# A change to a kernel

A Trainium2 kernel in raw Bass. Each change is traced through the code before it is run; then its result is given, and at the end why.

## The kernel

This version passes the check below. Parts that the changes do not touch are left out, as marked.

~~~python
from contextlib import ExitStack
import numpy as np
import concourse.bass as bass
from concourse import mybir
F32 = mybir.dt.float32
U8 = mybir.dt.uint8
ACT = mybir.ActivationFunctionType
ALU = mybir.AluOpType
AX = mybir.AxisListType
T, B, D = 112, 16, 256
N = T * B
S2, CD = 375, 192
GB = 4
G = B // GB
GT = GB * T
KP = 128
KW, KN = 125, 3
CR = CD // 2
# ... lines 19 to 21 left out
CLAMP = 10000.0
FMAX = float(np.finfo(np.float32).max)
class Signal:
    def __init__(self, sem, base=HEAD):
        self.sem, self.base = sem, base
    def at(self, n):
        return self.sem, self.base + n
    def advance(self, n):
        self.base += n
class Chain:
    def __init__(self, eng, signal):
        self.eng, self.counter, self.n, self.start = eng, signal, 0, 0
    def link(self, ins):
        ins.then_inc(self.counter.sem, 1)
        self.n += 1
        self.eng.wait_ge(*self.counter.at(self.start + self.n))
# ... lines 38 to 49 left out
class Core:
    def __init__(self, nc, ctx):
        self.nc, self.signals, self.tiles = nc, {}, 0
        self.X = ctx.enter_context(nc.sbuf_tensor("X", [T, B * D], F32))
        self.XT = ctx.enter_context(nc.sbuf_tensor("XT", [KP, 2, N], F32))
        self.ident = ctx.enter_context(nc.sbuf_tensor("ident", [KP, KP], F32))
        self.ps = ctx.enter_context(nc.psum_tensor("ps", [KP, 8, 512], F32))
        self.spark, self.sparks = ctx.enter_context(nc.sbuf_tensor("spark", [1, 64], F32)), 0
        for name in SIGNALS:
            self.signals[name] = Signal(ctx.enter_context(nc.semaphore(name)))
        for name in FROM_ZERO:
            self.signals[name] = Signal(ctx.enter_context(nc.semaphore(name)), 0)
    def tile(self, ctx, name, shape, dtype=F32):
        self.tiles += 1
        return ctx.enter_context(self.nc.sbuf_tensor(f"{name}_{self.tiles}", shape, dtype))
    def __getitem__(self, name):
        return self.signals[name]
    def advance(self, **events):
        for name, n in events.items():
            self.signals[name].advance(n)
    def table(self, act, fn):
        self.sparks += 1
        act.activation(self.spark[0:1, self.sparks:self.sparks + 1], self.spark[0:1, 0:1], fn)
    def x(self, b):
        return self.X[:, bass.ds(b * D, D)]
SIGNALS = ["vec_step", "act_step", "pool_step",
           "pack_in", "const_in", "ctx_in0", "ctx_in1", "exp_in0", "exp_in1", "toep_in0", "toep_in1",
           "x_in", "x_out", "stats_done", "rstd_done", "norm_done", "norm_tr", "norm_ev",
           "up_mm", "up_act", "up_used", "down_mm", "down_added",
           "lin_mm", "lin_act", "lin_vec",
           "rt_mm", "rt_ev", "rt_tr", "rt_lg", "gate_v", "gate_a", "gs_copied", "gt_tr", "gt_ev", "gb_mm", "gb_added",
           "rows_zeroed", "rg_const", "rg_chosen", "rg_counted", "rg_placed", "rg_in0", "rg_in1", "rg_out0",
           "rg_out1", "rg_turned", "rg_xT", "rg_up", "rg_hs", "rg_ut", "rg_first", "rg_hT", "rg_down", "rg_y",
# ... lines 83 to 89 stand in the diff
    total = layout["_total"]
    tile = k.tile(ctx, name, [KP, total], F32)
    def view(field, parts=None):
        off, p, cols = layout[field]
        return tile[0:(parts or p), off:off + cols]
    return tile, view
def chunks(ap, n):
    return ap.rearrange("p (k n) -> p k n", k=n)
def layer_norm(k, pack=None, keep=None, rms_w=None, source=None, plain=True, ahead=None,
               meanwhile=None):
    nc = k.nc
    src = source if source is not None else k.X
    with ExitStack() as ctx:
        sb = lambda n, s: k.tile(ctx, n, s, F32)
        st = sb("ln_st", [T, B * 6])
        mv = sb("ln_mv", [T, B * 2])
        rstd = sb("ln_rstd", [T, B])
        both = sb("ln_both", [T, B])
# ... lines 108 to 112 left out
        HB = B // 2
        stats, rdone, ndone, ntr, nev = (k[s] for s in ("stats_done", "rstd_done", "norm_done", "norm_tr",
                                                        "norm_ev"))
        with nc.Block(no_gpsimd_drain=True) as block:
            @block.sync
            def _(sp):
                if pack is not None:
                    tile, dram, total = pack
                    h = total // 2
                    sp.dma_start(tile[:, 0:h], dram[:, 0:h]).then_inc(k["pack_in"].sem, 16)
                    sp.dma_start(tile[:, h:total], dram[:, h:total]).then_inc(k["pack_in"].sem, 16)
                    if ahead is not None:
                        ahead(sp)
                    sp.wait_ge(*k["pack_in"].at(32))
            @block.vector
            def _(v):
                ch = Chain(v, k["vec_step"])
                ch.link(v.memset(half[:, :], -0.5))
                def moments(h):
                    cols = slice(h * HB, (h + 1) * HB)
# ... lines 133 to 138 left out
                    if plain:
                        v.tensor_scalar(tmp[:, cols], mv3[:, cols, 1], LN_EPS, None, ALU.add).then_inc(
                            stats.sem, 1)
                    else:
                        ch.link(v.tensor_tensor(both[:, cols], mv3[:, cols, 0], mv3[:, cols, 0], ALU.mult))
                        ch.link(v.tensor_tensor(both[:, cols], both[:, cols], mv3[:, cols, 1], ALU.add))
                        v.tensor_scalar(tmp[:, cols], both[:, cols], RMS_EPS, None, ALU.add).then_inc(stats.sem, 1)
                def second(h):
                    cols = slice(h * HB, (h + 1) * HB)
# ... lines 148 to 150 left out
                    v.tensor_scalar(tmp[:, cols], both[:, cols], RMS_EPS, None, ALU.add).then_inc(stats.sem, 1)
                scale = both if two_pows else rstd
                def normalise(h):
                    v.wait_ge(*rdone.at(h + 1 + (2 if two_pows else 0)))
                    if two_pows:
                        cols = slice(h * HB, (h + 1) * HB)
# ... lines 157 to 175 left out
            def _(g):
                for n in range(4 if two_pows else 2):
                    cols = slice(n % 2 * HB, (n % 2 + 1) * HB)
# ... lines 179 to 210 left out
        k.advance(pack_in=32 if pack is not None else 0, stats_done=4 if two_pows else 2,
                  rstd_done=4 if two_pows else 2, norm_done=B, norm_tr=B, norm_ev=B)
def feed_forward(k, name, dram, layout, experts, rows, hidden, gated, act_fn, gates=None, src=None):
    nc = k.nc
    src = k.XT if src is None else src
# ... lines 216 to 245 left out
        with nc.Block(no_gpsimd_drain=True) as block:
# ... lines 247 to 324 left out
        k.advance(up_mm=n * hidden, up_act=n * hidden, up_used=n * hidden if gated else 0, down_mm=n,
                  down_added=n * GB, exp_in0=16 * ((experts + 1) // 2), exp_in1=16 * (experts // 2))
# ... lines 327 to 329 left out
        sb = lambda n, s: k.tile(ctx, n, s, F32)
        lt = sb("rt_lt", [E, 2, GT])
        lg = sb("rt_lg_t", [T, B, E])
        ahead = sb("rt_ahead", [T, B, E])
        cmp = sb("rt_cmp", [T, B, E])
        ex = sb("rt_ex", [T, B, E])
        one = sb("rt_one", [T, B])
# ... lines 337 to 341 left out
        with nc.Block(no_gpsimd_drain=True) as block:
# ... lines 343 to 414 left out
        k.advance(rt_mm=G, rt_ev=G, rt_tr=G, rt_lg=G, gate_v=1, gate_a=1)
def add_second_biases(k, gates, n_g, b2, meanwhile=None):
# ... lines 417 to 420 left out
        with k.nc.Block(no_gpsimd_drain=True) as block:
# ... lines 422 to 439 left out
            def _(act):
                for q in range(B // 4):
                    act.wait_ge(*k["gt_tr"].at(q + 1))
                    act.activation(gT[:, 4 * q:4 * q + 4, :], chunks(k.ps[0:n_g, q, 0:4 * T], 4),
                                   ACT.Copy).then_inc(k["gt_ev"].sem, 1)
            @block.vector
            def _(v):
                v.tensor_copy(gs[:, :, :], g3).then_inc(k["gs_copied"].sem, 1)
                for b in range(0, B, 2):
                    v.wait_ge(*k["gb_mm"].at(b // 2 + 1))
                    v.tensor_tensor(k.X[:, b * D:(b + 2) * D], k.ps[0:T, 4 + b // 2 % 2, 0:2 * D],
                                    k.X[:, b * D:(b + 2) * D], ALU.add).then_inc(k["gb_added"].sem, 1)
        k.advance(gs_copied=1, gt_tr=B // 4, gt_ev=B // 4, gb_mm=B // 2, gb_added=B // 2)
def sub_ffn(k, ctx, name, packs, spec):
    lay, dram = packs[name]
    tile, p = pack_tile(k, ctx, name + "_pack", lay)
    gates = k.tile(ctx, name + "_gates", [T, spec["experts"] * B], F32)
    layer_norm(k, pack=(tile, dram, lay["_total"]))
# ... lines 458 to 460 left out
        E = lay["router"][2] // 2
# ... lines 462 to 469 left out
    E = len(logits)
    with ExitStack() as ctx:
        sb = lambda n, s: k.tile(ctx, n, s, F32)
# ... lines 473 to 476 left out
        with nc.Block(no_gpsimd_drain=True) as block:
# ... lines 478 to 497 left out
            def _(act):
                act.wait_ge(*k["gate_v"].at(1))
                act.activation(ex[:, :], ex[:, :], ACT.Exp).then_inc(k["gate_a"].sem, 1)
                act.wait_ge(*k["gt_tr"].at(1))
                act.activation(gT[:, :], k.ps[0:E, 4, 0:T], ACT.Copy).then_inc(k["gt_ev"].sem, 1)
            @block.tensor
            def _(pe):
                pe.wait_ge(*k["gate_v"].at(2))
                pe.transpose(k.ps[0:E, 4, 0:T], ex[:, :], k.ident[0:T, 0:T]).then_inc(k["gt_tr"].sem, 1)
                pe.wait_ge(*k["gt_ev"].at(1))
                pe.matmul(k.ps[0:T, 6, 0:D], gT[:, :], b2, start=True, stop=True).then_inc(k["gb_mm"].sem, 1)
        k.advance(gate_v=2, gate_a=1, gt_tr=1, gt_ev=1, gb_mm=1)
# ... lines 510 to 515 left out
KT = 128
# ... lines 517 to 530 left out
        sb = lambda n, sh: k.tile(ctx, n, sh, F32)
        earlier, ones = sb("earlier", [T, T]), sb("ones", [T, T])
# ... lines 533 to 538 left out
        two = sb("two", [T, B])
# ... lines 540 to 542 left out
        with nc.Block(no_gpsimd_drain=True) as block:
            @block.gpsimd
            def _(g):
                g.memset(ones[:, :], 1.0).then_inc(s["rg_const"].sem, 1)
                g.wait_ge(*s["rg_const"].at(1))
                g.affine_select(out=earlier[:, :], in_=ones[:, :], compare_op=ALU.is_gt, fill=0.0, base=0,
                                pattern=[[1, T]], channel_multiplier=-1).then_inc(s["rg_const"].sem, 1)
            @block.tensor
            def _(pe):
                pe.wait_ge(*s["rg_const"].at(2))
                pe.wait_ge(*s["rg_chosen"].at(1))
                pe.matmul(k.ps[0:T, 0, 0:E * B], earlier[:, :], flat(chosen), start=True, stop=True)
                pe.matmul(k.ps[0:T, 1, 0:E * B], ones[:, :], flat(chosen), start=True, stop=True).then_inc(
                    s["rg_counted"].sem, 1)
# ... lines 557 to 611 left out
        k.advance(rg_const=2, rg_chosen=1, rg_counted=1, rg_placed=1)
# ... lines 613 to 625 left out
    NT, total = route.tiles, layout["_total"]
    o1, o2, ob = (layout[f][0] for f in ("w1", "w2", "b1"))
    turned = (2 if gated else 1) * hidden
# ... lines 629 to 632 left out
        sb = lambda n, sh: k.tile(ctx, name + "_" + n, sh, F32)
# ... lines 634 to 637 left out
            first = sb("first", [KP, hidden, KT])
        y = sb("y", [KT, 2, D])
        x_in, y_out = [s["rg_in0"], s["rg_in1"]], [s["rg_out0"], s["rg_out1"]]
# ... lines 641 to 649 left out
        with nc.Block(no_gpsimd_drain=True) as block:
# ... lines 651 to 654 left out
                def store(t, u):
                    sp.wait_ge(*s["rg_y"].at(t + 1))
                    sp.dma_start(rows_out[bass.ds(t * KT, KT), :], y[:, u, :]).then_inc(y_out[u].sem, 16)
# ... lines 658 to 770 left out
        k.advance(rg_in0=16 * ((NT + 3) // 2), rg_in1=16 * ((NT + 2) // 2), rg_out0=16 * ((NT + 1) // 2),
                  rg_out1=16 * (NT // 2), rg_turned=NT + 1, rg_xT=NT + 1, rg_up=2 * NT, rg_hs=2 * NT,
                  rg_ut=2 * NT, rg_hT=NT, rg_first=NT if gated else 0, rg_down=NT, rg_y=NT)
# ... lines 774 to 779 left out
        with k.nc.Block(no_gpsimd_drain=True) as block:
# ... lines 781 to 799 left out
        k.advance(rg_added=B, **{f"rg_got{r}": 16 * PICKS * (B // ring) for r in range(ring)})
def sub_routed_ffn(k, ctx, name, packs, spec):
    E = spec["experts"]
    lay, dram = packs[name]
    tile, p = pack_tile(k, ctx, name + "_pack", lay)
# ... lines 805 to 814 left out
    layer_norm(k, pack=(tile, dram, lay["_total"]), keep=xn, ahead=load_experts)
# ... lines 816 to 819 left out
    k.advance(rg_put=16 * PICKS * B)
    with k.nc.Block(no_gpsimd_drain=True) as block:
        @block.tensor
        def _(pe):
            pe.wait_ge(*k["exp_in0"].at(16 * E))
    k.advance(exp_in0=16 * E)
    expert_tiles(k, route, name, weights, elay, k.rows_in, k.rows_out, spec["hidden"], spec["gated"], spec["act"])
    gather_results(k, route, name, k.rows_out)
def attention(k, name, pack, H, dh, self_attn=False, mask=False, clamp=False, head_mask=False):
    nc = k.nc
    HD = H * dh
    C = HD // KP
    HC = KP // dh
    OW = max(dh, 32)
    OH = KP // OW
    OC = H // OH
    kn, kw = (1, T) if self_attn else (KN, KW)
    keys = kn * kw
    kr = KP if self_attn else CR
    scale = float(dh) ** -0.5
    W = 4 if self_attn else 2
    UB = H // W
    U = 2 * UB
    TURNS = B // 2
    first_pass = mask or clamp
    wq, wk, wv, wo = (pack[n] for n in ("wq", "wk", "wv", "wo"))
    with ExitStack() as ctx:
        sb = lambda n, s, d=F32: k.tile(ctx, name + "_" + n, s, d)
        QT = sb("qT", [KP, C, N])
        src = sb("src", [KP, 2, 2, keys])
        KT = sb("kT", [KP, 2, C, keys])
        V = sb("v", [kw, 2, kn, H, OW])
        qm = sb("qm", [KP, 2, H, T])
        sa = sb("sa", [T, 2, 2, keys]) if first_pass else None
        P = sb("p", [T, 4, W, keys])
        PT = sb("pT", [kw, 2, kn, W, T])
        oT = sb("oT", [KP, 2, OC, T])
        mx = sb("mx", [T, 4, W])
        ng = sb("ng", [T, 4, W])
        rs = sb("rs", [T, 4, W])
        ri = sb("ri", [T, 4, W])
        mu8 = sb("mu8", [T, B * S2], U8) if mask else None
        mb = sb("mb", [T, 2, S2]) if mask else None
        s = k.signals
        ctx_in = [s["ctx_in0"], s["ctx_in1"]]
        sc_read = s["sc_read"] if first_pass else s["exp_done"]
# ... lines 866 to 893 left out
        order = list(places.values())
        SHARE, TURN, OUT = (2, 3, 4) if UB == 8 else (1, 2, 3)
        END = OUT + 1
        def stream(eng, step, before_loop=lambda i: None, after_loop=lambda: None):
# ... lines 898 to 907 left out
        def scores(n):
            if RING == 4:
                return k.ps[0:T, n % 4, 0:512].rearrange("p (j n) -> p j n", j=W)[:, :, 0:keys]
            return k.ps[0:T, 2 * (n % 2):2 * (n % 2) + 2, 0:keys]
# ... lines 912 to 917 left out
        def batch_of(i, n):
            return 2 * i + n // UB, (n // UB) % 2, n % UB
        with nc.Block(no_gpsimd_drain=True) as block:
# ... lines 921 to 924 left out
                                 .broadcast_to([T, B * S2])).then_inc(s["x_in"].sem, 16)
# ... lines 926 to 1000 left out
                        last.then_inc(s["wo_mm"].sem, 1)
# ... lines 1002 to 1015 left out
                        last.then_inc(s["sc_mm"].sem, 1)
# ... lines 1017 to 1025 left out
                        last.then_inc(s["pt_mm"].sem, 1)
# ... lines 1027 to 1040 left out
                        last.then_inc(s["pv_mm"].sem, 1)
# ... lines 1042 to 1082 left out
                        last.then_inc(s["exp_done"].sem, 1)
# ... lines 1084 to 1088 left out
                                       ACT.Copy).then_inc(s["pt_ev_a"].sem, 1)
# ... lines 1090 to 1094 left out
                            s["ot_ev"].sem, 1)
# ... lines 1096 to 1100 left out
            def _(v):
# ... lines 1102 to 1107 left out
                def spread_mask(b, u):
                    v.tensor_scalar(mb[:, u, :], mu8[:, bass.ds(b * S2, S2)], -1.0, FMAX, ALU.add,
                                    ALU.mult).then_inc(s["mask_done"].sem, 1)
# ... lines 1111 to 1121 left out
                def in_bank6(i, n, place, first, last_turn):
                    b, u, p = batch_of(i, n)
                    kind, c = places.get((p, place), (None, 0))
                    if kind == "V" and not (last_turn and n >= UB):
                        store_v(b + 1, 1 - u, c)
                    if kind == "O" and not (first and n < UB):
                        v.wait_ge(*s["wo_mm"].at(b))
                        v.tensor_tensor(k.x(b - 1), k.ps[0:T, 6, 0:D], k.x(b - 1), ALU.add).then_inc(
                            s["res_done"].sem, 1)
                        if "bo" in pack:
                            v.wait_ge(*s["res_done"].at(b))
                            ch.link(v.tensor_tensor(k.x(b - 1), pack["bo"][0:T, :], k.x(b - 1), ALU.add))
                def step(i, n, first, last_turn):
# ... lines 1135 to 1138 left out
                    if n < U:
                        v.wait_ge(*s["sc_mm"].at(i * U + n + 1))
                        at = scores(n)
                        r = n % 4
                        if first_pass:
                            v.wait_ge(*s["exp_done"].at(i * U + n - 1))
                            if clamp:
                                v.tensor_scalar(sa[:, n % 2, :, :], at, CLAMP / scale, -CLAMP / scale, ALU.min,
                                                ALU.max).then_inc(s["sc_read"].sem, 1)
                            else:
                                if p == 0:
                                    v.wait_ge(*s["mask_done"].at(b + 1))
                                v.scalar_tensor_tensor(
                                    sa[:, n % 2, :, :], at, scale,
                                    mb[:, u, :].unsqueeze(1).broadcast_to([T, 2, keys]), ALU.mult,
                                    ALU.add).then_inc(s["sc_read"].sem, 1)
                            v.wait_ge(*s["sc_read"].at(i * U + n + 1))
                            at = sa[:, n % 2, :, :]
                        ch.link(v.tensor_reduce(mx[:, r, :], at, AX.X, ALU.max))
                        v.tensor_scalar(ng[:, r, :], mx[:, r, :], -1.0 if mask else -scale, None,
                                        ALU.mult).then_inc(s["max_done"].sem, 1)
                    m = n - SHARE
                    if m < U and not (first and m < 0):
                        v.wait_ge(*s["exp_done"].at(i * U + m + 1))
# ... lines 1163 to 1175 left out
                        last.then_inc(s["prob_done"].sem, 1)
# ... lines 1177 to 1186 left out
                else:
                    v.memset(src[CR:CR + 1, :, :, :], 1.0).then_inc(s["ones_row"].sem, 1)
                if mask:
                    v.wait_ge(*s["x_in"].at(16))
                    spread_mask(0, 0)
                for j in range(kn):
                    store_v(0, 0, j)
                stream(v, step, lambda i: ch.turn(i - 1, per), lambda: ch.end(TURNS - 2))
                in_bank6(TURNS - 1, U + END - 1, "late", False, True)
                ch.close()
        units = TURNS * U
        k.advance(lin_mm=G * C, lin_act=G * C, x_in=16 if mask else 0, v_padded=1 if OW > dh else 0,
                  ones_row=0 if self_attn else 1)
        k.advance(xs_copied=B if self_attn else 0, kt_mm=B * C, kt_ev=B * C, v_mm=B * kn, v_ev=B * kn, qm_done=B,
                  sc_mm=units, sc_read=units if first_pass else 0, max_done=units, exp_done=units, prob_done=units,
                  pt_mm=units, pt_ev_a=units, pv_mm=units, ot_ev=B, wo_mm=B,
# ... lines 1203 to 1209 stand in the diff
    for f in ("wq", "wk", "wv"):
        pack[f] = chunks(pack[f], 2)
    heads_out = KP // max(spec["dh"], 32)
    pack["wo"] = chunks(pack["wo"], spec["H"] // heads_out)
    layer_norm(k, pack=(tile, dram, lay["_total"]))
    attention(k, name, pack, **spec)
ATTENTION = {
    "L0_xattn": dict(H=16, dh=16, clamp=True),
    "L1_xattn": dict(H=8, dh=64),
    "L2_xattn": dict(H=16, dh=16, mask=True),
    "L3_attn": dict(H=16, dh=16, self_attn=True, head_mask=True),
}
def head_rows(dh):
    return np.repeat(np.eye(KP // dh, dtype=np.float32), dh, axis=0)
def spread_heads(wo, H, dh):
    wide = np.zeros((H, max(dh, 32), wo.shape[1]), np.float32)
    wide[:, :dh] = wo.reshape(H, dh, -1)
    return wide.reshape(-1, wo.shape[1])
def with_bias_row(w, bias):
    out = np.zeros((CR + 1, 2, w.shape[1]), np.float32)
    out[:CR] = w.reshape(2, CR, -1).transpose(1, 0, 2)
    if bias is not None:
        out[CR, 1] = bias
    return out.reshape(CR + 1, -1)
def host_attention(name, a):
    w = {key[len(name) + 1:]: v for key, v in a.items() if key.startswith(name + "_")}
    spec = ATTENTION[name]
# ... lines 1237 to 1247 stand in the diff
    if "bo" in w:
        f["bo"] = on_rows(w["bo"])
    return {name: packed(f)}
def sub_l3_xattn(k, ctx, name, packs):
    nc = k.nc
    lay, dram = packs[name]
    tile, p = pack_tile(k, ctx, name + "_pack", lay)
    wq, wk, wv = (chunks(p(n), 2) for n in ("wq", "wk", "wv"))
    scale = float(D) ** -0.5
    s = k.signals
    sb = lambda n, sh: k.tile(ctx, name + "_" + n, sh, F32)
    src = sb("src", [CR + 1, 2, 2, S2])
    def bias_row(g):
        g.wait_ge(*s["rstd_done"].at(2))
        g.memset(src[CR:CR + 1, :, :, :], 1.0).then_inc(s["pool_step"].sem, 1)
        g.wait_ge(*s["pool_step"].at(1))
    layer_norm(k, pack=(tile, dram, lay["_total"]), meanwhile=bias_row)
    k.advance(pool_step=1)
    qT = sb("qT", [KP, 2, 2, T])
    KT = sb("kT", [KP, 2, 2, S2])
    V = sb("v", [KW, 2, KN, D])
    P = sb("p", [T, 2, S2])
    PT = sb("pT", [KW, 2, KN, T])
    mx, ng, rs, ri = (sb(n, [T, 2]) for n in ("mx", "ng", "rs", "ri"))
    ctx_in = [s["ctx_in0"], s["ctx_in1"]]
    TURNS = B // 2
    with nc.Block(no_gpsimd_drain=True) as block:
        @block.sync
        def _(sp):
            with sp.Fori(0, TURNS) as i:
                for u in range(2):
                    sp.wait_ge(*s["v_mm"].at((i * 2 + u - 1) * KN))
                    sp.dma_start(src[0:CR, u, :, :], k.aps["in_ctx"][bass.ds(i * 2 + u, 1), :, :, :]
                                 .rearrange("b p c n -> (b p) c n")).then_inc(ctx_in[u].sem, 16)
        @block.tensor
        def _(pe):
            with pe.Fori(0, TURNS) as i:
                for u in range(2):
                    b = i * 2 + u
                    pe.wait_ge(*ctx_in[u].at((i + 1) * 16))
# ... lines 1288 to 1293 left out
                    for c in range(2):
                        pe.wait_ge(*s["kt_ev"].at(b * 2 + c - 1))
                        for kc in range(2):
                            rows = CR + kc
# ... lines 1298 to 1300 left out
                    for j in range(KN):
                        pe.wait_ge(*s["v_ev"].at(b * KN + j - 1))
                        bank = 3 + (u * KN + j) % 2
                        for kc in range(2):
                            rows = CR + kc
# ... lines 1306 to 1308 left out
                for u in range(2):
# ... lines 1310 to 1312 left out
                    pe.wait_ge(*s["exp_done"].at(b - 1))
# ... lines 1314 to 1316 left out
                    last.then_inc(s["sc_mm"].sem, 1)
# ... lines 1318 to 1325 left out
                    last.then_inc(s["pt_mm"].sem, 1)
# ... lines 1327 to 1331 left out
                    last.then_inc(s["pv_mm"].sem, 1)
# ... lines 1333 to 1352 left out
                                   accum_out=rs[:, u:u + 1]).then_inc(s["exp_done"].sem, 1)
# ... lines 1354 to 1358 left out
                        s["pt_ev_a"].sem, 1)
# ... lines 1360 to 1376 left out
                        s["max_done"].sem, 1)
# ... lines 1378 to 1383 left out
                                           ALU.add).then_inc(s["res_done"].sem, 1)
# ... lines 1385 to 1393 left out
NCH = T // CH
GCH = GB * NCH
# ... lines 1396 to 1459 left out
def sub_l0_attn(k, ctx, name, packs):
# ... lines 1461 to 1591 left out
    with ExitStack() as mid:
        sb = lambda n, sh: k.tile(mid, name + "_" + n, sh, F32)
        BH, HV = B * 4, D // 4
# ... lines 1595 to 1619 left out
            def _(act):
                act.wait_ge(*s["p_a"].at(1))
                act.activation(sq[:, :], O[:, :], ACT.Square).then_inc(s["p_b"].sem, 1)
                act.activation(GV[:, :], GV[:, :], ACT.Silu).then_inc(s["p_b"].sem, 1)
            @block.gpsimd
            def _(g):
                g.wait_ge(*s["p_a"].at(2))
                g.tensor_tensor(rstd[:, :], var[:, :], half[:, :], ALU.pow).then_inc(s["p_c"].sem, 1)
# ... lines 1628 to 1656 left out
            def _(g):
                g.memset(KA[:, 1, :, :, :], 0.0)
                g.memset(PP[:, 1, :, :], 0.0).then_inc(s["p_h"].sem, 1)
# ... lines 1660 to 1796 left out
        def _(pe):
            with pe.Fori(0, G) as g:
                for c in range(C):
                    pe.wait_ge(*s["lin_act"].at(g * C + c - C + 1))
                    for kc in range(2):
                        last = pe.matmul(k.ps[:, c, 0:GT], w[:, kc, c * KP:(c + 1) * KP],
                                         k.XT[:, kc, bass.ds(g * GT, GT)], start=(kc == 0), stop=(kc == 1))
                    last.then_inc(s["lin_mm"].sem, 1)
        @block.scalar
        def _(act):
            k.table(act, fn)
            with act.Fori(0, G) as g:
                for c in range(C):
                    act.wait_ge(*s["lin_mm"].at(g * C + c + 1))
                    act.activation(dst[:, c, bass.ds(g * GT, GT)], k.ps[:, c, 0:GT], fn,
                                   bias=bias[:, c:c + 1] if bias is not None else 0.0).then_inc(
                                       s["lin_act"].sem, 1)
# ... lines 1814 to 1851 left out
                def _(sp):
                    sp.wait_ge(*rows_ready.at(2))
                    sp.dma_start(rows_dram[T:2 * T - 1, :], zero[0:T - 1, :]).then_inc(rows_out.sem, 16)
                    sp.dma_start(rows_dram[0:T, :], hT[:, :]).then_inc(rows_out.sem, 16)
                    sp.wait_ge(*rows_out.at(32))
                    load_toeplitz(sp, 0)
                    load_toeplitz(sp, 1)
# ... lines 1859 to 1966 left out
                def _(sp):
                    for q in range(2, NQ):
                        sp.wait_ge(*prod.at((q - 1) * per))
                        load_toeplitz(sp, q)
# ... lines 1971 to 2066 left out
        def step(i, n):
            for lag, part in parts:
                m = n - lag
                if isinstance(i, int) and not 0 <= 4 * i + m < B:
                    continue
                part(4 * i + m, m % 4)
# ... lines 2073 to 2083 left out
        def _(g):
            x3 = k.X[:, :].rearrange("p (b d) -> p b d", b=B)
            g.tensor_tensor(k.X[:, :], k.X[:, :], U[:, :], ALU.add).then_inc(s["pool_step"].sem, 1)
            g.wait_ge(*s["pool_step"].at(1))
            g.tensor_tensor(x3, x3, p("p2_b")[0:T, :].unsqueeze(1).broadcast_to([T, B, D]), ALU.add)
            g.drain()
# ... lines 2090 to 2197 left out
            def _(g):
                g.memset(k.spark[:, :], 0.0)
# ... lines 2200 to 2203 left out
            def _(v):
                raise_all(v, 0)
            @block.scalar
            def _(act):
                raise_all(act, 1)
            @block.tensor
            def _(pe):
                raise_all(pe, 2)
            @block.sync
            def _(sp):
                raise_all(sp, 3)
# ... lines 2215 to 2220 left out
            def _(v):
                v.memset(routed_zeros[:, :], 0.0).then_inc(k["vec_step"].sem, 1)
                v.wait_ge(*k["vec_step"].at(1))
            @block.scalar
            def _(act):
                act.wait_ge(*k["vec_step"].at(1))
                act.dma_start(k.rows_in.rearrange("(n p) d -> p n d", p=KT),
                              routed_zeros[:, :].unsqueeze(1).broadcast_to([KT, tiles, D])).then_inc(
                                  k["rows_zeroed"].sem, 16)
            @block.sync
            def _(sp):
                sp.dma_start(k.X[:, :].rearrange("t (b d) -> t b d", b=B),
                             aps["in_x"].rearrange("b t d -> t b d")).then_inc(k["x_in"].sem, 16)
                sp.wait_ge(*k["x_in"].at(16))
            @block.gpsimd
            def _(g):
                g.memset(k.ident[:, :], 0.0).then_inc(k["pool_step"].sem, 1)
                g.wait_ge(*k["pool_step"].at(1))
                g.affine_select(out=k.ident[:, :], in_=k.ident[:, :], compare_op=ALU.not_equal, fill=1.0, base=0,
                                pattern=[[-1, KP]], channel_multiplier=1).then_inc(k["pool_step"].sem, 1)
                g.wait_ge(*k["pool_step"].at(2))
# ... lines 2242 to 2254 left out
            def _(sp):
                sp.dma_start(aps["out"].rearrange("b t d -> t b d"),
                             k.X[:, :].rearrange("t (b d) -> t b d", b=B)).then_inc(k["x_out"].sem, 16)
                sp.wait_ge(*k["x_out"].at(16))
                sp.wait_ge(*k["rows_zeroed"].at(16))
def by_rows(w, rows=KP):
    return w.reshape(-1, rows, w.shape[1]).transpose(1, 0, 2).reshape(rows, -1)
# ... lines 2262 to 2323 left out
~~~

## The check

Each version is built for the chip and then run in the instruction-level simulator with its race detector on. The run must end, and the outputs must be finite and agree with the reference within bounds. A version can fail by a data race, a semaphore race, a deadlock, NaN or inf, wrong values, a read of memory that it has not written, or a refusal by the build. The simulator fills memory that was never written with NaN and refuses most reads of bytes that still belong to an earlier tile.

## Change 1, to the kernel above

~~~diff
--- before.py
+++ after.py
@@ -83,7 +83,7 @@
            "rg_added",
            "v_padded", "ones_row", "kt_mm", "kt_ev", "v_mm", "v_ev", "qm_done", "ctx_used", "xs_copied",
            "sc_mm", "sc_read", "max_done", "exp_done", "prob_done", "pt_mm", "pt_ev_a",
-           "pv_mm", "ot_ev", "wo_mm", "res_done", "mask_done",
+           "pv_mm", "ot_ev", "wo_mm", "res_done", "mask_done", "job_mm", "job_out", "ri_done",
            "p_a", "p_b", "p_c", "p_d", "p_e", "p_f", "p_g", "p_h", "p_i", "p_j", "p_k", "p_l"]
 FROM_ZERO = ["rg_put", "rg_got0", "rg_got1", "rg_got2", "rg_got3"]
 def pack_tile(k, ctx, name, layout):
@@ -1203,7 +1203,360 @@
                   res_done=B, mask_done=B if mask else 0)
         if not self_attn:
             k.advance(ctx_in0=TURNS * 16, ctx_in1=TURNS * 16)
+def context_attention(k, ctx, name, packs, H, dh, mask=False, clamp=False):
+    nc = k.nc
+    lay, dram = packs[name]
+    tile, p = pack_tile(k, ctx, name + "_pack", lay)
+    pack = {f: p(f) for f in lay if f != "_total"}
+    C = H * dh // KP
+    HD = H * dh
+    wq, wk, wv = (chunks(pack[f], 2) for f in ("wq", "wk", "wv"))
+    wo = chunks(pack["wo"], C)
+    R = max(dh, 32)
+    E = R // dh
+    UB = H // 2
+    U = 2 * UB
+    TURNS = B // 2
+    kr = CR
+    scale = float(dh) ** -0.5
+    first_pass = mask or clamp
+    OBUF = 512 // (C * T)
+    sb = lambda n, sh, d=F32: k.tile(ctx, name + "_" + n, sh, d)
+    src = sb("src", [KP, 2, 2, S2])
+    KT = sb("kT", [KP, 2, C, S2])
+    V = sb("v", [KW, 2, KN, HD // R, R + (E - 1) * dh])
+    qm = sb("qm", [KP, 2, E, C, T])
+    bqs = sb("bqs", [KP, E * C])
+    sa = sb("sa", [T, 2, 2, S2]) if first_pass else None
+    P = sb("p", [T, 4, 2, S2])
+    PT = sb("pT", [KW, 2, KN, 2, T])
+    oT = sb("oT", [KP, 2, C, T])
+    ng, rs, ri = (sb(n, [T, 4, 2]) for n in ("ng", "rs", "ri"))
+    mu8 = sb("mu8", [T, B * S2], U8) if mask else None
+    mb = sb("mb", [T, 2, S2]) if mask else None
+    s = k.signals
+    ctx_in = [s["ctx_in0"], s["ctx_in1"]]
+    sc_read = s["sc_read"] if clamp else s["max_done"] if mask else s["exp_done"]
+    job_mm, job_out = s["job_mm"], s["job_out"]
+    def load_context(sp, b, u):
+        sp.dma_start(src[0:CR, u, :, :], k.aps["in_ctx"][bass.ds(b, 1), :, :, :]
+                     .rearrange("b p c n -> (b p) c n")).then_inc(ctx_in[u].sem, 16)
+    def first_loads(sp):
+        for u in range(2):
+            load_context(sp, u, u)
+        if mask:
+            sp.dma_start(mu8[:, :], k.aps["in_mask"].rearrange("(a b) n -> a (b n)", a=1)
+                         .broadcast_to([T, B * S2])).then_inc(s["x_in"].sem, 16)
+    def constants(g):
+        ch = Chain(g, s["pool_step"])
+        g.wait_ge(*s["rstd_done"].at(2))
+        ch.link(g.memset(src[CR:CR + 1, :, :, :], 1.0))
+        if E > 1:
+            ch.link(g.memset(V[:, :, :, :, :], 0.0))
+        if "bq" in pack:
+            g.wait_ge(*s["pack_in"].at(32))
+            for e in range(E):
+                ch.link(g.tensor_tensor(bqs[:, e * C:(e + 1) * C], pack["bq"],
+                                        pack["qs"][:, e:e + 1].broadcast_to([KP, C]), ALU.mult))
+        constants.links = ch.n
+    layer_norm(k, pack=(tile, dram, lay["_total"]), ahead=first_loads, meanwhile=constants)
+    k.advance(pool_step=constants.links)
+    if UB == 8:
+        places = {(0, "a"): ("K", 0), (1, "b"): ("K", 1), (2, "a"): ("Q", 0), (4, "b"): ("O", 0),
+                  (5, "b"): ("V", 0), (6, "a"): ("V", 1), (7, "b"): ("V", 2)}
+        TURN, OUT = 3, 4
+    else:
+        places = {(0, "a"): ("K", 0), (0, "b"): ("K", 1), (1, "a"): ("K", 2), (1, "b"): ("K", 3),
+                  (2, "a"): ("Q", 0), (2, "b"): ("O", 0), (2, "c"): ("V", 0), (3, "b"): ("V", 1),
+                  (3, "c"): ("V", 2)}
+        TURN, OUT = 1, 2
+    order = list(places.values())
+    JN, J_OUT = len(order), order.index(("O", 0))
+    first_jobs = [what for what in order if what[0] != "O"]
+    J_Q, J_V = order.index(("Q", 0)), order.index(("V", KN - 1))
+    def job_count(b, j, opening=False, closing=False):
+        if opening:
+            return JN + j - (1 if j > J_OUT else 0)
+        if closing:
+            return b * JN + (JN - 1 if b < B else 0)
+        return b * JN + JN - 1 + j
+    def prepared(b, j):
+        if isinstance(b, int) and b == 0:
+            return JN - 1
+        return job_count(b - 1, j, opening=isinstance(b, int) and b == 1)
+    def place(i, n, at, first, last_turn):
+        b, u, p = batch_of(i, n)
+        if (p, at) not in places:
+            return None
+        kind, c = places[p, at]
+        opening, closing = first and n < UB, last_turn and n >= UB
+        if (kind == "O" and opening) or (kind != "O" and closing):
+            return None
+        return kind, c, b, u, job_count(b, order.index((kind, c)), opening, closing)
+    def batch_of(i, n):
+        return 2 * i + n // UB, (n // UB) % 2, n % UB
+    def stream(eng, step):
+        for n in range(U):
+            step(0, n, True, False)
+        with eng.Fori(1, TURNS - 1) as i:
+            for n in range(U):
+                step(i, n, False, False)
+        for n in range(U + OUT + 1):
+            step(TURNS - 1, n, False, True)
+    def heads(m):
+        if E == 1:
+            return [(m, j, 0) for j in range(2)]
+        c, e, sp = m // 4, m // 2 % 2, m % 2
+        return [(c, 2 * sp + j, e) for j in range(2)]
+    def scores(n):
+        return k.ps[0:T, 2 * (n % 2):2 * (n % 2) + 2, 0:S2]
+    turned = k.ps[0:KW, 4:6, :].rearrange("p b (c n) -> p (b c) n", c=2)[:, 0:KN, 0:2 * T]
+    def out_cols(u, c):
+        at = (u % OBUF) * C * T + c * T
+        return slice(at, at + T)
+    with nc.Block(no_gpsimd_drain=True) as block:
+        @block.sync
+        def _(sp):
+            for b in (2, 3):
+                sp.wait_ge(*job_mm.at(prepared(b - 2, J_V)))
+                load_context(sp, b, b % 2)
+            with sp.Fori(2, TURNS) as i:
+                for u in range(2):
+                    sp.wait_ge(*job_mm.at(prepared(i * 2 + u - 2, J_V)))
+                    load_context(sp, i * 2 + u, u)
+        @block.gpsimd
+        def _(g):
+            if "bo" in pack:
+                x3 = k.X[:, :].rearrange("p (b d) -> p b d", b=B)
+                g.tensor_tensor(x3, x3, pack["bo"][0:T, :].unsqueeze(1).broadcast_to([T, B, D]),
+                                ALU.add).then_inc(s["pool_step"].sem, 1)
+            with g.Fori(0, TURNS) as i:
+                for m in range(U):
+                    g.wait_ge(*s["ri_done"].at(i * U + m + 1))
+                    g.tensor_tensor(P[:, m % 4, :, :], P[:, m % 4, :, :],
+                                    ri[:, m % 4, :].unsqueeze(2).broadcast_to([T, 2, S2]),
+                                    ALU.mult).then_inc(s["prob_done"].sem, 1)
+        @block.tensor
+        def _(pe):
+            def project(kind, c, b, u, bank):
+                if kind == "K":
+                    if c == 0:
+                        pe.wait_ge(*ctx_in[u].at(8 * (b - u) + 16))
+                    for kc in range(2):
+                        last = pe.matmul(k.ps[:, bank, 0:S2], wk[0:kr, kc, c * KP:(c + 1) * KP],
+                                         src[0:kr, u, kc, :], start=(kc == 0), stop=(kc == 1))
+                elif kind == "Q":
+                    for c in range(C):
+                        for kc in range(2):
+                            last = pe.matmul(k.ps[:, bank, c * T:(c + 1) * T], wq[:, kc, c * KP:(c + 1) * KP],
+                                             k.XT[:, kc, bass.ds(b * T, T)], start=(kc == 0), stop=(kc == 1))
+                else:
+                    for kc in range(2):
+                        rows = kr + kc
+                        last = pe.matmul(k.ps[0:KW, bank, 0:HD], src[0:rows, u, kc, c * KW:(c + 1) * KW],
+                                         wv[0:rows, kc, :], start=(kc == 0), stop=(kc == 1))
+                last.then_inc(job_mm.sem, 1)
+            def job(i, n, at, first, last_turn):
+                what = place(i, n, at, first, last_turn)
+                if what is None:
+                    return
+                kind, c, b, u, count = what
+                pe.wait_ge(*job_out.at(count - 1))
+                if kind != "O":
+                    project(kind, c, b + 1, 1 - u, 6)
+                    return
+                pe.wait_ge(*s["ot_ev"].at(b))
+                for c in range(C):
+                    last = pe.matmul(k.ps[0:T, 6, 0:D], oT[:, 1 - u, c, :], wo[:, c, :], start=(c == 0),
+                                     stop=(c == C - 1))
+                last.then_inc(job_mm.sem, 1)
+            def step(i, n, first, last_turn):
+                if n < U and n % 2 == 0:
+                    b, u, p = batch_of(i, n)
+                    if p == 0:
+                        pe.wait_ge(*job_out.at(prepared(b, J_Q)))
+                    for q in (n, n + 1):
+                        pe.wait_ge(*sc_read.at(i * U + q - 1))
+                        for j, (c, strip, e) in enumerate(heads(q % UB)):
+                            rows = slice(strip * R, strip * R + R)
+                            last = pe.matmul(scores(q)[:, j, :], qm[rows, u, e, c, :], KT[rows, u, c, :],
+                                             start=True, stop=True)
+                        last.then_inc(s["sc_mm"].sem, 1)
+                job(i, n, "a", first, last_turn)
+                m = n - TURN
+                if m < U and not (first and m < 0):
+                    pe.wait_ge(*s["prob_done"].at(i * U + m + 1))
+                    pe.wait_ge(*s["pt_ev_a"].at(i * U + m))
+                    for kc in range(KN):
+                        for j in range(2):
+                            last = pe.transpose(turned[:, kc, j * T:(j + 1) * T],
+                                                P[:, m % 4, j, kc * KW:(kc + 1) * KW], k.ident[0:T, 0:T])
+                    last.then_inc(s["pt_mm"].sem, 1)
+                job(i, n, "b", first, last_turn)
+                m = n - OUT
+                if m < U and not (first and m < 0):
+                    b, u, p = batch_of(i, m)
+                    pe.wait_ge(*s["pt_ev_a"].at(i * U + m + 1))
+                    if p == 0:
+                        pe.wait_ge(*job_out.at(prepared(b, J_V)))
+                        pe.wait_ge(*s["ot_ev"].at(b - OBUF + 1))
+                    for kc in range(KN):
+                        for j, (c, strip, e) in enumerate(heads(p)):
+                            last = pe.matmul(k.ps[strip * R:strip * R + R, 7, out_cols(u, c)],
+                                             V[:, u, kc, c * (KP // R) + strip, e * dh:e * dh + R],
+                                             PT[:, m % 2, kc, j, :], start=(kc == 0 and e == 0),
+                                             stop=(kc == KN - 1 and e == E - 1))
+                    last.then_inc(s["pv_mm"].sem, 1)
+                job(i, n, "c", first, last_turn)
+            for j, (kind, c) in enumerate(first_jobs):
+                if j >= 6:
+                    pe.wait_ge(*job_out.at(6))
+                project(kind, c, 0, 0, j % 6)
+            stream(pe, step)
+        @block.scalar
+        def _(act):
+            def store(kind, c, u, bank):
+                if kind == "K":
+                    last = act.activation(KT[:, u, c, :], k.ps[:, bank, 0:S2], ACT.Identity,
+                                          bias=pack["bk"][:, c:c + 1] if "bk" in pack else 0.0)
+                else:
+                    at = chunks(k.ps[:, bank, 0:C * T], C)
+                    for e in range(E):
+                        by = pack["qs"][:, e:e + 1] if E > 1 else scale
+                        if "bq" in pack:
+                            for c in range(C):
+                                last = act.activation(qm[:, u, e, c, :], at[:, c, :], ACT.Identity, scale=by,
+                                                      bias=bqs[:, e * C + c:e * C + c + 1])
+                        else:
+                            last = act.activation(qm[:, u, e, :, :], at, ACT.Copy, scale=by)
+                last.then_inc(job_out.sem, 1)
+            def job(i, n, at, first, last_turn):
+                what = place(i, n, at, first, last_turn)
+                if what is None or what[0] not in ("K", "Q"):
+                    return
+                kind, c, b, u, count = what
+                act.wait_ge(*job_mm.at(count))
+                act.wait_ge(*s["sc_mm"].at(b * UB))
+                store(kind, c, 1 - u, 6)
+            def step(i, n, first, last_turn):
+                b, u, p = batch_of(i, n)
+                if p == OUT and not (first and n < UB):
+                    act.wait_ge(*s["pv_mm"].at(b * UB))
+                    act.wait_ge(*job_mm.at(job_count(b - 2, J_OUT)))
+                    cols = slice(out_cols(1 - u, 0).start, out_cols(1 - u, C - 1).stop)
+                    act.activation(oT[:, 1 - u, :, :], chunks(k.ps[:, 7, cols], C), ACT.Copy).then_inc(
+                        s["ot_ev"].sem, 1)
+                if n < U:
+                    act.wait_ge(*s["max_done"].at(i * U + n + 1))
+                    act.wait_ge(*s["pt_mm"].at(i * U + n - 3))
+                    for j in range(2):
+                        at = sa[:, n % 2, j, :] if first_pass else scores(n)[:, j, :]
+                        last = act.activation(P[:, n % 4, j, :], at, ACT.Exp, bias=ng[:, n % 4, j:j + 1],
+                                              scale=-1.0 if mask else 1.0, accum_out=rs[:, n % 4, j:j + 1])
+                    last.then_inc(s["exp_done"].sem, 1)
+                job(i, n, "a", first, last_turn)
+                m = n - TURN
+                if m < U and not (first and m < 0):
+                    act.wait_ge(*s["pt_mm"].at(i * U + m + 1))
+                    act.wait_ge(*s["pv_mm"].at(i * U + m - 1))
+                    act.activation(PT[:, m % 2, :, :, :].rearrange("p c h t -> p c (h t)"), turned,
+                                   ACT.Copy).then_inc(s["pt_ev_a"].sem, 1)
+                job(i, n, "b", first, last_turn)
+            k.table(act, ACT.Exp)
+            for j, (kind, c) in enumerate(first_jobs):
+                if kind != "V":
+                    act.wait_ge(*job_mm.at(j + 1))
+                    store(kind, c, 0, j % 6)
+            stream(act, step)
+        @block.vector
+        def _(v):
+            def store(j, u, bank):
+                at = k.ps[0:KW, bank, 0:HD]
+                if E == 1:
+                    out = V[:, u, j, :, :]
+                    at = at.rearrange("p (h d) -> p h d", d=dh)
+                else:
+                    out = V[:, u, j, :, :].rearrange("p g (x d) -> p g x d", d=dh)[:, :, 0:3:2, :]
+                    at = at.rearrange("p (g e d) -> p g e d", e=E, d=dh)
+                v.tensor_copy(out, at).then_inc(job_out.sem, 1)
+            def job(i, n, at, first, last_turn):
+                what = place(i, n, at, first, last_turn)
+                if what is None or what[0] not in ("V", "O"):
+                    return
+                kind, c, b, u, count = what
+                v.wait_ge(*job_mm.at(count))
+                if kind == "V":
+                    v.wait_ge(*s["pv_mm"].at(b * UB))
+                    store(c, 1 - u, 6)
+                else:
+                    v.tensor_tensor(k.x(b - 1), k.ps[0:T, 6, 0:D], k.x(b - 1), ALU.add).then_inc(job_out.sem, 1)
+            def share(i, m, first):
+                if m < U and not (first and m < 0):
+                    v.wait_ge(*s["exp_done"].at(i * U + m + 1))
+                    v.reciprocal(ri[:, m % 4, :], rs[:, m % 4, :]).then_inc(s["ri_done"].sem, 1)
+            def maxima(i, n):
+                r = n % 4
+                v.wait_ge(*s["sc_mm"].at(i * U + n + 1))
+                at = scores(n)
+                if clamp:
+                    v.wait_ge(*s["exp_done"].at(i * U + n - 1))
+                    v.tensor_scalar(sa[:, n % 2, :, :], at, CLAMP, -CLAMP, ALU.min, ALU.max).then_inc(
+                        s["sc_read"].sem, 1)
+                    v.wait_ge(*s["sc_read"].at(i * U + n + 1))
+                    at = sa[:, n % 2, :, :]
+                v.tensor_reduce(ng[:, r, :], at, AX.X, ALU.max, negate=True).then_inc(s["max_done"].sem, 1)
+            def share_and_masked_maxima(i, n, first):
+                if n < U:
+                    b, u, p = batch_of(i, n)
+                    if p == 0:
+                        v.wait_ge(*s["mask_done"].at(b + 1))
+                    v.wait_ge(*s["sc_mm"].at(i * U + n + 1))
+                share(i, n - 1, first)
+                if n < U:
+                    for j in range(2):
+                        last = v.tensor_tensor_reduce(sa[:, n % 2, j, :], scores(n)[:, j, :], mb[:, u, :], -1.0,
+                                                      FMAX, ALU.add, ALU.min, ng[:, n % 4, j:j + 1])
+                    last.then_inc(s["max_done"].sem, 1)
+            def step(i, n, first, last_turn):
+                if n > 0 or not first:
+                    job(i, n - 1, "c", first, last_turn)
+                if mask:
+                    share_and_masked_maxima(i, n, first)
+                elif UB == 4:
+                    share(i, n - 1, first)
+                    if n < U:
+                        maxima(i, n)
+                else:
+                    if n < U:
+                        maxima(i, n)
+                    share(i, n - 1, first)
+                job(i, n, "a", first, last_turn)
+                job(i, n, "b", first, last_turn)
+                b, u, p = batch_of(i, n)
+                if mask and p == UB // 2 and not (last_turn and n >= UB):
+                    spread_mask(b + 1, 1 - u)
+            def spread_mask(b, u):
+                v.tensor_scalar(mb[:, u, :], mu8[:, bass.ds(b * S2, S2)], -1.0, FMAX, ALU.add,
+                                ALU.mult).then_inc(s["mask_done"].sem, 1)
+            if mask:
+                v.wait_ge(*s["x_in"].at(16))
+                spread_mask(0, 0)
+            for j, (kind, c) in enumerate(first_jobs):
+                if kind == "V":
+                    v.wait_ge(*job_mm.at(j + 1))
+                    store(c, 0, j % 6)
+            if "bo" in pack:
+                v.wait_ge(*s["pool_step"].at(1))
+            stream(v, step)
+    units = TURNS * U
+    k.advance(sc_mm=units, sc_read=units if clamp else 0, max_done=units, exp_done=units, ri_done=units,
+              prob_done=units, pt_mm=units, pt_ev_a=units, pv_mm=units, ot_ev=B, job_mm=B * JN, job_out=B * JN,
+              x_in=16 if mask else 0, mask_done=B if mask else 0, ctx_in0=TURNS * 16, ctx_in1=TURNS * 16,
+              pool_step=1 if "bo" in pack else 0)
 def sub_attention(k, ctx, name, packs, spec):
+    if not spec.get("self_attn"):
+        context_attention(k, ctx, name, packs, **spec)
+        return
     lay, dram = packs[name]
     tile, p = pack_tile(k, ctx, name + "_pack", lay)
     pack = {f: p(f) for f in lay if f != "_total"}
@@ -1237,11 +1590,14 @@
     H, dh = spec["H"], spec["dh"]
     turned = spec.get("self_attn")
     m = {n: (w[n].T if turned else w[n]) for n in ("Wq", "Wk", "Wv", "Wo")}
-    f = dict(wq=by_rows(m["Wq"]), wo=by_rows(spread_heads(m["Wo"], H, dh)), hmask=head_rows(dh))
+    f = dict(wq=by_rows(m["Wq"]))
     if turned:
+        f.update(wo=by_rows(spread_heads(m["Wo"], H, dh)), hmask=head_rows(dh))
         f.update(wk=by_rows(m["Wk"]), wv=by_rows(m["Wv"]), bv=on_rows(w["bv"]), hm=on_rows(w["head_mask"]))
     else:
-        f.update(wk=by_rows(m["Wk"], CR), wv=with_bias_row(m["Wv"], w.get("bv")))
+        f.update(wo=by_rows(m["Wo"]), wk=by_rows(m["Wk"], CR), wv=with_bias_row(m["Wv"], w.get("bv")))
+        if dh < 32:
+            f.update(qs=head_rows(dh).reshape(KP, -1, 32 // dh).sum(axis=1) * np.float32(dh) ** -0.5)
     for n in ("bq", "bk"):
         if n in w:
             f[n] = columns(w[n])
~~~

### Trace

1. Hunks in order.
 - Signals `job_mm`, `job_out`, `ri_done` are added.
 - `context_attention` is new. It has a job stream over PSUM bank 6 and scores in banks 0-3. Transposes use banks 4-5, PV uses bank 7, and Pool does the division by row sums. Tiles are `src`, `KT`, `V`, `qm`, `bqs`, `sa`, `P`, `PT`, `oT`, `ng`, `rs`, `ri`, `mu8`, `mb`.
 - `sub_attention` sends the L0, L1 and L2 cross attentions there.
 - The host packs a plain `wo`, drops `hmask`, and adds `qs` for dh below 32.

2. Shapes. L0/L2: C=2, R=32, E=2, UB=8, U=16, OBUF=512//224=2. L1: C=4, R=64, E=1, UB=4, U=8, OBUF=512//448=1. The Q job fills at most 4*112=448 columns, and scores fill 375; both fit one bank. L1's `src`, `KT`, `V`, `qm`, `P`, `PT`, `oT` come to about 55 KB. X, XT and a pack near 17 KB keep the sum far below 208 KiB.

3. Do job counts match increments? UB=8 gives JN=7, with 6 prologue jobs. In batch 0, K0 has count 7 and V2 (j=6) has 7+6-1=12. Batch 1 starts at 1*7+6=13, which is next. Batch 15 issues O only: 15*7+6=111, one after batch 14's last, 14*7+6+6=110. Batch 16 gives 112 = B*JN, matching the advance. UB=4 (JN=9): prologue 8, batch 0 ends 9+8-1=16, batch 1 starts 17, the end is 144. All agree.

4. Can ACT and DVE increments of `job_out` satisfy a wait wrongly? In the L1 prologue, PE waits for 6 before job 6. Only six jobs exist by then, so all are needed. Later each job first runs `pe.wait_ge(*job_out.at(count - 1))`, which serialises the increments and protects bank 6. Banks 0-5 are released by `prepared(0, J_Q)`=JN-1 before the first score. No competing increment remains.

5. Context loads. Batch 2 goes to slot 0 after `job_mm` reaches JN-1. Batch 3 waits for batch 1's last V, and the Fori at i=2 waits for `job_count(1, J_V)`. PE waits `8*(b-u)+16`: 16 for batches 0 and 1, 32 for 2 and 3, 128 for 14 and 15. Each load on a semaphore is issued only after its predecessor was consumed, so the Trainium skill's warning about two DMAs in flight sharing one semaphore is met. The ones row at partition 96 is written by Pool in `constants`, inside the layer norm's block and disjoint from the DMA's rows 0:96.

6. Does PE write bank 7 while ACT reads it? With OBUF=2, PV of batch b waits only for `ot_ev.at(b - 1)`, so batch b-1 may still be unread. Different columns would not help: the Trainium skill's PSUM page says one bank and quadrant collides whatever the address. PE's order at p=4 is scores, job "a", transposes of m=1, job "b", then PV of m=0. `(4, "b")` is the O job, which waits `ot_ev.at(b)`. That is the read of batch b-1, so it completes before the first PV of batch b. Batch 0 has no earlier read. For L1, `b-OBUF+1=b` waits directly. The collision is closed.

7. PV accumulation. L0 unit 0 writes strips 0,1 with e=0, unit 1 strips 2,3, unit 2 strips 0,1 with e=1 and start false. Between units 0 and 2 no start falls in strips 0,1 of bank 7, so their bits stay set. V columns are [head e=0, zeros, head e=1]. Slices 0:32 and 16:48 put the heads in rows 0:16 and 16:32, and Pool zeroed the middle. That matches the unspread `wo`. Score row tiles j=0 and j=1 use separate banks.

8. Rings. Exp n writes `P[n%4]` after `pt_mm` n-3, so unit n-4 is transposed. That in turn needed `prob_done` and `ri_done`, which covers reuse of `rs` and `ri`. `PT[m%2]` waits `pv_mm` m-1. `sa[n%2]` is covered by `exp_done` n-1 (clamp), or by `share(n-1)` waiting for n (mask). L1 scores are released by `exp_done`, L0 by `sc_read`, L2 by `max_done`; each is the last reader. `oT[1-u]` waits for the O job of place batch b-2. `KT` and `qm` stores wait `sc_mm` b*UB, V stores `pv_mm` b*UB.

9. Deadlock, L1 at p=2. ACT needs PV of unit -1, which PE issues at step 1 after ACT's step-0 evacuation. PE's Q is stored by ACT after exp 2, which needs DVE's maximum at step 2. DVE needs exp 1 and scores issued at PE step 2's head. O follows Q, DVE adds it at step 2, V0 is stored at DVE step 3's head, then share(2) frees Pool for PE's transpose of unit 2. V2 at `(3, "c")` is stored at the next trip's n=0 through `batch_of(i, -1)` = batch 2i-1, p=3. The last trip runs n to 10, where O of batch 16 stands. For UB=8, O at step 4 needs ACT step 4, which needs only PE step 3. No cycle.

10. Arithmetic. `qs` sums an eye over strips, leaving [128,2] with dh^-0.5 where head parity is e; `bqs` carries the same factor, so exp at scale 1 is right. Clamping scaled scores at 10000 equals the old raw bound. For the mask, `sa=-(s+mb)`, minimum from FMAX, gives minus the maximum, and exp with scale -1 gives 1 for a wholly masked row, never inf. This rests on `tensor_tensor_reduce` taking scale, initial value, op0, op1 in that order; its signature is not printed and the Trainium skill does not say.

11. `constants` reads `pack["qs"]` if "bq" exists, but `qs` is packed only for dh below 32. Whether L1 has a query bias is in left-out input lines. `bo` is added once to all of X by Pool, and DVE waits `pool_step` 1 before any residual add. Each operand Pool touches is in SBUF.

12. Weighing: no printed line leaves a fault. The riskiest new access is PV into the other half of bank 7 beside ACT's read, closed by `pe.wait_ge(*s["ot_ev"].at(b))` in the O job just before it. What remains is builder acceptance of the fused reduce and a possible L1 query bias, both unprinted. The forecast is a pass.

Verdict before the run: it passes the check (chance of passing: 77 in 100).

### Result

The version passed the check. It also gave the right result on a Trainium2 chip.

## Why change 1 passed

A near version failed with a data race:

~~~text
RaceCondition: Serialization hazard (Pool instruction with Q7 core 6 writing SBUF partitions 96-111 then Pool instruction with Q7 core 0 writing SBUF partitions 96-111): the earlier instruction is Pool instruction #16 and engine Pool is only synchronized with Pool instructions through #14 when the current instruction issues; two Q7 cores both reading, or both writing, the same 16 SBUF partitions at the same time can corrupt data and hang the Pool engine (seen on trn2 hardware). Make the Pool engine wait for the earlier instruction's completion before it issues the current one.
Earlier instruction:
[cut]
~~~

From that version to this one:

~~~diff
--- before.py
+++ after.py
@@ -1250,4 +1250,5 @@
     def constants(g):
         ch = Chain(g, s["pool_step"])
+        g.wait_ge(*s["rstd_done"].at(2))
         ch.link(g.memset(src[CR:CR + 1, :, :, :], 1.0))
         if E > 1:
~~~

The easiest break is in Pool's `constants`, run during the layer norm. `g.memset(src[CR:CR + 1, :, :, :], 1.0)` starts at partition CR = 96. Q7 cores are counted from an operand's start partition, so core 0 writes there. A Pool instruction over T = 112 partitions from 0 uses core 6 for 96-111.

The line `g.wait_ge(*s["rstd_done"].at(2))` makes Pool wait for the layer norm's last `rstd_done` increment before that memset. The counter advances by 2 without `two_pows`.

The near version lacks only this line. Its message reports "Q7 core 6 writing SBUF partitions 96-111 then Pool instruction with Q7 core 0 writing SBUF partitions 96-111", with Pool synchronized only through #14 while the earlier instruction is #16. The pair is not named. Likely #16 is the layer norm's second Pool `pow`, whose lines are left out, and the later one is the memset.

The buffers differ; the clash is two cores at the same 16 partitions. The rule and the core count come from the message. The Trainium skill's GPSIMD page adds only that consecutive Pool instructions are no barrier between the cores. The passing kernel had the same wait in `bias_row`, while the old `attention` did its ones-row memset on the vector engine.

The trace in hindsight. The forecast was right. Its bank 7, ring and job-count arguments hold (steps 3, 6, 8), but the risk shown by the near run was never closed. Step 5 placed the Pool memset at partition 96 inside the layer norm's block and tested it only against the DMA's rows 0:96. The `rstd_done` wait was not mentioned, and step 12 called bank 7 the riskiest access. 

Step 10 rested on a guess at the argument order of `tensor_tensor_reduce`, and step 11 on left-out input lines about an L1 query bias. The pass settles both doubts: the build and the values agree with the order assumed, and no missing `qs` stopped the build.

To carry over. When a change puts Pool work at a nonzero start partition close behind other Pool work, count the Q7 cores from each operand's start, and look for a completion wait wherever different cores meet on the same 16 partitions, even in different tiles.
